# A change to a kernel

A Trainium2 kernel in raw Bass. Each change is traced through the code before it is run; then its result is given, and at the end why.

## The inputs

From the reference program:

~~~python
kernel_name = 'mk_seq_preln_d2_jaxref_r8_9b059a'
~~~

The reference program's inputs, by name, type and shape:

~~~text
L0_attn_x: bfloat16 [1, 2048, 256]
L0_attn_W_qkv: bfloat16 [256, 768]
L0_attn_b_qkv: bfloat16 [768]
L0_attn_W_out: bfloat16 [256, 256]
L0_attn_b_out: bfloat16 [256]
L0_ffn_router_w: float32 [2048, 256]
L0_ffn_router_b: float32 [2048]
L0_ffn_expert_w: float32 [8, 256, 256]
L0_ffn_expert_b: float32 [8, 256]
L1_attn_d_kv_w: float32 [64, 256]
L1_attn_d_kv_b: float32 [64]
L1_attn_u_k_w: float32 [2048, 64]
L1_attn_u_k_b: float32 [2048]
L1_attn_u_v_w: float32 [2048, 64]
L1_attn_u_v_b: float32 [2048]
L1_attn_d_q_w: float32 [64, 256]
L1_attn_d_q_b: float32 [64]
L1_attn_u_q_w: float32 [2048, 64]
L1_attn_u_q_b: float32 [2048]
L1_attn_qr_w: float32 [1024, 64]
L1_attn_qr_b: float32 [1024]
L1_attn_out_w: float32 [256, 2048]
L1_attn_out_b: float32 [256]
L1_ffn_SU_ug: float32 [256]
L1_ffn_SU_dp: float32 [1024]
L1_ffn_Wscale_ug: float32 [2048]
L1_ffn_Wscale_dp: float32 [256]
L1_ffn_W_up: float32 [1024, 256]
L1_ffn_W_gate: float32 [1024, 256]
L1_ffn_W_down: float32 [256, 1024]
~~~

## The kernel

This version passes the check below. Parts that the changes do not touch are left out, as marked.

~~~python
from contextlib import ExitStack
import concourse.bass as bass
from concourse import mybir
F32 = mybir.dt.float32
BF16 = mybir.dt.bfloat16
F32R = mybir.dt.float32r
ACT = mybir.ActivationFunctionType
ALU = mybir.AluOpType
AX_X = mybir.AxisListType.X
P = 128
BANK = 512
EPS = 1e-5
MASKED = -1e30
class Signal:
    def __init__(self, sem):
        self.sem, self.n, self.trip, self.per = sem, 0, None, 0
    def by(self, ins, step=1):
        ins.then_inc(self.sem, step)
        self.n += step
        return self.n
    def lift(self, eng):
        eng.sem_inc(self.sem, 1)
        self.n += 1
    def wait(self, eng, n=None):
        n = self.n if n is None else n
        eng.wait_ge(self.sem, n if self.trip is None else self.trip * self.per + n)
    def enter(self, trip, per):
        self.trip, self.per, self.start = trip, per, self.n
    def leave(self, trips):
        assert self.n - self.start == self.per, (self.n - self.start, self.per)
        self.n, self.trip = self.start + trips * self.per, None
def decoder_two_layers(nc, x_in, wq0, bq0, wk0, bk0, wv, bv, wout, bout, rwT, rb, ewT, eb,
# ... lines 33 to 35 left out
    T, D = x_in.shape[1], x_in.shape[2]
    NT, KD, NB = T // P, D // P, T // BANK
    NH = 16
    HD = 16
    E, O = 8, D
    C = 64
    DH = 128
    INTER = wupT.shape[1]
    NI = INTER // P
    pe, dve, act, pool, sp = nc.tensor, nc.vector, nc.scalar, nc.gpsimd, nc.sync
    top = ExitStack()
    def sb(ctx, name, shape, dt=F32):
        return ctx.enter_context(nc.sbuf_tensor(name, shape, dt))
    def signal(name):
        return Signal(top.enter_context(nc.semaphore(name)))
    with top:
        psS = top.enter_context(nc.psum_tensor("psS", [P, 4 * BANK], F32))
        psT = [top.enter_context(nc.psum_tensor(f"psT{i}", [P, BANK], F32)) for i in range(2)]
        psO = top.enter_context(nc.psum_tensor("psO", [P, BANK], F32))
        psP = top.enter_context(nc.psum_tensor("psP", [P, BANK], F32))
# ... lines 56 to 70 left out
        s_lg = signal("s_lg")
        s_lc = signal("s_lc")
        s_gap = signal("s_gap")
        s_sig = signal("s_sig")
        s_ex = signal("s_ex")
        s_mix = signal("s_mix")
# ... lines 77 to 80 left out
        def link(ins):
            s_dve.by(ins)
            s_dve.wait(dve)
        def load(sig, dst, src, eng=None):
            sig.by((eng or sp).dma_start(dst, src), 16)
        def broadcast(src):
            return src.partition_broadcast(P)
        ident = sb(top, "ident", [P, P])
        identb = sb(top, "identb", [P, P], BF16)
        x2 = sb(top, "x2", [P, NT, D])
# ... lines 91 to 94 left out
        def layernorm(x, h):
# ... lines 96 to 100 left out
            link(ins)
            s_ln.by(dve.tensor_scalar(rstd[:, :], mv[:, :, 1], EPS, None, ALU.add))
            s_ln.wait(act)
            s_sq.by(act.activation(rstd[:, :], rstd[:, :], ACT.Sqrt))
            s_sq.wait(dve)
            link(dve.reciprocal(rstd[:, :], rstd[:, :]))
            for t in range(NT):
                s_h.by(dve.tensor_scalar(h[:, t, :], x[:, t, :], mv[:, t, 0:1], rstd[:, t:t + 1],
                                         ALU.subtract, ALU.mult))
        def to_features(h, hT, idn, dt):
            per = 4 if dt == F32 else 8
# ... lines 112 to 114 left out
            for g in range(len(jobs) // per):
                bank = psT[g % 2][:, :] if dt == F32 else psTb[g % 2]
                freed[g % 2][0].wait(pe, freed[g % 2][1])
                for n, (t, k) in enumerate(jobs[g * per:(g + 1) * per]):
# ... lines 119 to 123 left out
                if g % 2:
                    s_mm.wait(act)
                    freed[1] = (s_eva, s_eva.by(act.copy(dst, bank[:, 0:per * P])))
                else:
                    s_mm.wait(dve)
# ... lines 129 to 137 left out
        with ExitStack() as L:
# ... lines 139 to 142 left out
            PAIRS, W = NH // 2, HD + 1
# ... lines 144 to 161 left out
            PT = sb(L, "PT0", [P, 2, 4 * 3 * BANK + 10 * P], BF16)
# ... lines 163 to 180 left out
            link(dve.tensor_copy(maskb[:, :], maskf[:, :]))
            dve.tensor_scalar(bq_f[:, :], bq_b[:, :], HD ** -0.5, None, ALU.mult)
            dve.tensor_copy(bk_f[:, :], bk_b[:, :])
            dve.memset(nmp[:, :], 0.0)
# ... lines 185 to 189 left out
            for t in range(NT):
                bank = (psO, psP)[t % 2]
                s_ev.wait(pe, freed[t % 2])
                for k in range(KD):
# ... lines 194 to 197 left out
                freed[t % 2] = s_ev.by(dve.tensor_tensor(vtok[:, t, :, 0:HD], bank[:, 0:D].rearrange("p (h d) -> p h d", d=HD),
                                                         bv_s[:, :].rearrange("p (h d) -> p h d", d=HD), ALU.add))
            s_ev.wait(pe)
            s_ev.wait(pool)
# ... lines 202 to 223 left out
            def own_steps():
                for sig in (s_wp, s_vp, s_sh):
                    sig.wait(pool)
            def take_pair(slot):
                s_pq.wait(pool)
                s_qk0.wait(pool)
                flat = lambda a: a.rearrange("p k a n -> p k (a n)")
                for dst, src in ((wq_p[:, :, :], flat(wq_s[:, :, slot, :])), (wk_p[:, :, :], flat(wk_s[:, :, slot, :])),
                                 (b_p[:, 0:1], bq_f[:, slot]), (b_p[:, 1:2], bk_f[:, slot])):
                    own_steps()
                    s_wp.by(pool.tensor_copy(dst, src))
            def project(c, what, par):
# ... lines 236 to 240 left out
                for k in range(KD):
                    ins = pe.matmul(psP[:, :], w[:, k, :], hAT[:, k, cols], start=(k == 0), stop=(k == KD - 1))
                s_pq.by(ins)
                s_pq.wait(act)
                (s_qc, s_sb)[what].wait(act)
                if what == 1:
                    s_qk0.by(act.activation(kT[:, par, cols], psP[:, :], ACT.Identity, bias=b_p[:, 1:2], scale=1.0))
                else:
                    for h, rows in enumerate(half):
                        s_qk0.by(act.activation(qA[rows, c % 2, h, :], psP[rows, :], ACT.Identity, bias=b_p[rows, 0:1],
                                                scale=HD ** -0.5))
            def maxima(c, par, after, par_after):
                ready = s_qk0.n
                n = 0
                for r in range(4):
                    for h in range(2):
                        for j in range(c + 1):
                            w = BANK if j < c else (r + 1) * P
                            x = tok["bankA"]
                            bank = psT[x]
                            tok["bankA"] = 1 - x
                            s_ma.wait(pe, tok["freeA"][x])
# ... lines 263 to 269 left out
                            if n == 0:
                                s_nx.wait(dve)
                            s_ma.by(dve.tensor_reduce(pm[:, h, r, j:j + 1], bank[:, 0:w], AX_X, ALU.max))
                            tok["freeA"][x] = s_ma.n
                            n += 1
                            if n == 2 and tok["unfinished"] is not None:
                                finish_shift()
                            if n == 3:
# ... lines 278 to 283 left out
                s_nx.by(dve.tensor_reduce(nmp[:, :].rearrange("p (h c) -> p h c", h=2)[:, :, 32:36],
                                          pm[:, :, :, 0:c + 1], AX_X, ALU.max, negate=True))
                tok["unfinished"] = c
            def finish_shift():
                c, tok["unfinished"] = tok["unfinished"], None
                cols = slice(c * BANK, (c + 1) * BANK)
                s_nx.wait(pe)
                s_qk0.wait(pe)
                s_ns.wait(pe)
                s_nt.by(pe.transpose(psP[:, :].bitcast(BF16)[:, 0:P], nmp[:, :], identb[:, :]))
                s_nt.wait(dve)
                s_sh.wait(dve)
                s_ns.by(dve.tensor_copy(nmT[:, :], psP[:, :].bitcast(BF16)[:, 0:P]))
                s_sb.wait(dve, tok["used"][c])
                s_qk0.wait(dve, tok["q_at"][c])
# ... lines 299 to 301 left out
                for h, rows in enumerate((slice(32, 64), slice(96, P))):
                    own_steps()
                    s_sh.by(pool.tensor_tensor(qB[rows, h, cols].rearrange("p (r q) -> p r q", r=4),
                                               nmT[rows, None, :].broadcast_to([32, 4, P]), blocks[rows, :, :], ALU.mult))
                tok["shift"][c] = s_sh.n
            def exponentials0(par, c, h, u):
# ... lines 308 to 312 left out
                for job in lists:
# ... lines 314 to 319 left out
                    for m, off, r in job:
                        w = BANK - r * P
                        at_bank = psS[:, x * BANK + off - start:x * BANK + off - start + w]
                        diag = m >= 4 * c
                        ins = pe.matmul(at_bank, kT[:, par, m * P:(m + 1) * P],
# ... lines 325 to 331 left out
                    s_pb.wait(act, tok["pb"][b])
                    s_eb.by(act.activation(PT[:, b, start:start + width], psS[:, x * BANK:x * BANK + width], ACT.Exp))
                    yield
            def weighted(pair, par, c, h, u, done):
# ... lines 336 to 341 left out
                for r in range(4):
                    for m in range(4 * c + r + 1):
                        off = place.get(m, m * BANK) + r * P
                        ins = pe.matmul(psO[:, r * W:(r + 1) * W], PT[:, b, off:off + P], v_p[:, par, m, h, :],
                                        start=(m == 0), stop=(m == 4 * c + r))
                    if r < 3:
# ... lines 348 to 351 left out
                s_no.wait(act)
                s_ob.by(act.copy(sums[:, h, 4 * c:4 * c + 4, :], psO[:, 0:4 * W].rearrange("p (r w) -> p r w", w=W)))
                if c == 3:
                    s_ob.wait(dve)
                    link(dve.reciprocal(rs[:, h, :], sums[:, h, :, HD]))
                    s_no.by(dve.tensor_tensor(ctx0[:, :, bass.ds((pair * 2 + h) * HD, HD)], sums[:, h, :, 0:HD],
                                              rs[:, h, :, None].broadcast_to([P, NT, HD]), ALU.mult))
            tok = {"bankA": 0, "freeA": [s_ma.n - 1, s_ma.n], "bankB": 0, "unfinished": None,
                   "used": [s_sb.n] * 4, "shift": [0] * 4, "pb": [s_pb.n - 1, s_pb.n], "q_at": [s_qk0.n] * 4}
            take_pair(slice(0, 1))
# ... lines 362 to 369 left out
            tok["shift"] = [s_sh.n - 4, s_sh.n - 2, s_sh.n, 0]
            with nc.Fori(0, PAIRS // 2) as two:
                for sig, per in per_trip0.items():
                    sig.enter(two, per)
                tok["used"] = [s_sb.n] * 4
                waiting, u = iter(()), 0
                for par in range(2):
                    pair = two * 2 + par
                    s_pb.wait(pool)
                    own_steps()
                    s_vp.by(pool.tensor_copy(v_p[:, par, :, :, :], vtok[:, :, bass.ds(pair * 2, 2), :]))
                    take_pair(bass.ds(pair + 1, 1))
                    def ahead():
                        yield from maxima(3, par, 0, 1 - par)
                        for c in range(3):
                            yield from maxima(c, 1 - par, c + 1, 1 - par)
# ... lines 386 to 388 left out
                    for c in range(4):
                        for h in range(2):
                            for q, _ in enumerate(exponentials0(par, c, h, u)):
                                if job >= 3:
                                    next(steps, None)
                                job += 1
                                if q >= 1:
                                    next(waiting, None)
                                next(steps, None)
                                if q == 2 * c + 1:
                                    for _ in waiting:
                                        pass
                            waiting = weighted(pair, par, c, h, u, s_eb.n)
                            u += 1
                    for _ in steps:
                        pass
                finish_shift()
                for _ in waiting:
                    pass
                for sig in per_trip0:
                    sig.leave(PAIRS // 2)
            s_no.wait(pe)
            for k in range(KD):
                for g in range(NT // 8):
                    s_ev.wait(pe)
                    for m in range(8):
                        ins = pe.transpose(psTb[0][:, m * P:(m + 1) * P], ctx0[:, g * 8 + m, k * P:(k + 1) * P], identb[:, :])
                    s_mm.by(ins)
                    s_mm.wait(dve)
                    s_ev.by(dve.tensor_copy(ctx0T[:, k, g * 8 * P:(g + 1) * 8 * P], psTb[0]))
            s_ev.wait(pe)
            freed = [s_ev.n] * 2
            for t in range(NT):
                bank = (psO, psP)[t % 2]
                s_ev.wait(pe, freed[t % 2])
                for k in range(KD):
                    ins = pe.matmul(bank[:, 0:D], ctx0T[:, k, t * P:(t + 1) * P], wout_s[:, k, :],
                                    start=(k == 0), stop=(k == KD - 1))
                s_mm.by(ins)
                s_mm.wait(dve)
                link(dve.tensor_tensor(x2[:, t, :], bank[:, 0:D], bout_s[:, :], ALU.add))
                freed[t % 2] = s_ev.by(dve.tensor_tensor(x1[:, t, :], x2[:, t, :], x1[:, t, :], ALU.add))
            s_ev.wait(dve)
            nc.all_engine_barrier()
        with ExitStack() as L:
            hB = sb(L, "hB", [P, NT, D], BF16)
            hBT = sb(L, "hBT", [P, KD, T], BF16)
            EO = E * O
            wf = sb(L, "wf", [P, KD, EO])
            bf = sb(L, "bf", [1, EO])
            rw3 = [sb(L, f"rw{s}", [P, KD, EO], BF16) for s in range(3)]
            ew3 = [sb(L, f"ew{s}", [P, KD, EO], BF16) for s in range(3)]
            b3 = [sb(L, f"b3{s}", [1, 2, EO], BF16) for s in range(3)]
            onesb = sb(L, "onesb", [1, P], BF16)
            Lg = sb(L, "Lg", [P, E, O])
            hi4 = sb(L, "hi4", [P, 4, O])
            lo4 = sb(L, "lo4", [P, 4, O])
            tmp = sb(L, "tmp", [P, 2, O])
            gap = sb(L, "gap", [P, O])
            w12 = sb(L, "w12", [P, 2, O], BF16)
            sel = sb(L, "sel", [P, E, 2, O], BF16)
            csum = sb(L, "csum", [P, E])
            def split3(dst, src):
                for s in range(3):
                    link(dve.tensor_copy(dst[s], src))
                    if s < 2:
                        link(dve.tensor_tensor(src, src, dst[s], ALU.subtract))
            link(dve.memset(onesb[:, :], 1.0))
            for q, (w, b, parts) in enumerate(((rwT, rb, rw3), (ewT, eb, ew3))):
                s_dve.wait(sp)
                load(s_load1, wf[:, :, :], w.rearrange("(k p) n -> p k n", p=P))
                load(s_load1, bf[:, :], b)
                s_load1.wait(dve)
                split3([p[:, :, :] for p in parts], wf[:, :, :])
                split3([p[:, q, :] for p in b3], bf[:, :])
            s_dve.wait(pe)
            layernorm(x1, hB)
            to_features(hB, hBT, identb[:, :], BF16)
            def products(bank, t, parts, q, cols):
                for s in range(3):
                    for k in range(KD):
                        pe.matmul(bank, hBT[:, k, t * P:(t + 1) * P], parts[s][:, k, cols],
                                  start=(s == 0 and k == 0), stop=False)
                for s in range(3):
                    ins = pe.matmul(bank, onesb[:, :], b3[s][:, q, cols], start=False, stop=(s == 2))
                return ins
            def logits(t):
                s_lc.wait(pe)
                for j in range(4):
                    s_lg.by(products(psS[:, j * BANK:(j + 1) * BANK], t, rw3, 0, slice(j * BANK, (j + 1) * BANK)))
            def experts(t):
                s_mix.wait(pe)
                for j, bank in enumerate((psT[0], psT[1], psO, psP)):
                    s_ex.by(products(bank[:, :], t, ew3, 1, slice(j * BANK, (j + 1) * BANK)))
            logits(0)
            for t in range(NT):
                experts(t)
                s_mix.wait(act)
                for j in range(4):
                    s_lg.wait(act, 4 * t + j + 1)
                    s_lc.by(act.copy(Lg[:, 2 * j:2 * j + 2, :], psS[:, j * BANK:(j + 1) * BANK].rearrange("p (e o) -> p e o", o=O)))
                s_lc.wait(dve)
                if t + 1 < NT:
                    logits(t + 1)
                dve.tensor_tensor(hi4[:, :, :], Lg[:, 0:4, :], Lg[:, 4:8, :], ALU.max)
                link(dve.tensor_tensor(lo4[:, :, :], Lg[:, 0:4, :], Lg[:, 4:8, :], ALU.min))
                dve.tensor_tensor(tmp[:, :, :], hi4[:, 0:2, :], hi4[:, 2:4, :], ALU.min)
                link(dve.tensor_tensor(lo4[:, 0:2, :], lo4[:, 0:2, :], lo4[:, 2:4, :], ALU.max))
                link(dve.tensor_tensor(hi4[:, 0:2, :], hi4[:, 0:2, :], hi4[:, 2:4, :], ALU.max))
                link(dve.tensor_tensor(lo4[:, 0:2, :], lo4[:, 0:2, :], tmp[:, :, :], ALU.max))
                dve.tensor_tensor(tmp[:, 0, :], hi4[:, 0, :], hi4[:, 1, :], ALU.min)
                link(dve.tensor_tensor(lo4[:, 0, :], lo4[:, 0, :], lo4[:, 1, :], ALU.max))
                link(dve.tensor_tensor(hi4[:, 3, :], hi4[:, 0, :], hi4[:, 1, :], ALU.max))
                link(dve.tensor_tensor(lo4[:, 3, :], lo4[:, 0, :], tmp[:, 0, :], ALU.max))
                s_gap.by(dve.tensor_tensor(gap[:, :], hi4[:, 3, :], lo4[:, 3, :], ALU.subtract))
                s_gap.wait(act)
                act.activation(w12[:, 0, :], gap[:, :], ACT.Sigmoid)
                s_sig.by(act.activation(w12[:, 1, :], gap[:, :], ACT.Sigmoid, scale=-1.0))
                best = hi4[:, 3:4, :].broadcast_to([P, E, O])
                second = lo4[:, 3:4, :].broadcast_to([P, E, O])
                dve.tensor_tensor(sel[:, :, 0, :], Lg[:, :, :], best, ALU.is_equal)
                link(dve.tensor_tensor(sel[:, :, 1, :], Lg[:, :, :], second, ALU.is_equal))
                s_sig.wait(dve)
                dve.tensor_tensor(sel[:, :, 0, :], sel[:, :, 0, :], w12[:, 0:1, :].broadcast_to([P, E, O]), ALU.mult)
                link(dve.tensor_tensor(sel[:, :, 1, :], sel[:, :, 1, :], w12[:, 1:2, :].broadcast_to([P, E, O]), ALU.mult))
                link(dve.tensor_reduce(csum[:, :], sel[:, :, :, :].rearrange("p e s o -> p e (s o)"), AX_X, ALU.add))
                for e in range(E):
                    bank = (psT[0], psT[1], psO, psP)[e // 2]
                    s_ex.wait(dve, 4 * t + e // 2 + 1)
                    prev = x1[:, t, :] if e == 0 else x2[:, t, :]
                    ins = dve.scalar_tensor_tensor(out=x2[:, t, :], in0=bank[:, (e % 2) * O:(e % 2 + 1) * O],
                                                   scalar=csum[:, e:e + 1], in1=prev, op0=ALU.mult, op1=ALU.add)
                    if e < E - 1:
                        link(ins)
                s_mix.by(ins)
            s_mix.wait(dve)
            nc.all_engine_barrier()
        first_layer.close()
        with ExitStack() as L:
            SLOTS = NH + 1
            SCALE = float(DH + C) ** -0.5
            latent, rotary = slice(C, 2 * C), slice(0, C)
            lat_hi = sb(L, "lat_hi", [P, T], F32R)
            lat_lo = sb(L, "lat_lo", [P, T], F32R)
            kv_both = sb(L, "kv_both", [P, NT, 2 * C], F32R)
            BT = sb(L, "BT", [P, SLOTS, D])
            fold_hi = sb(L, "fold_hi", [C, SLOTS, C], F32R)
            fold_lo = sb(L, "fold_lo", [C, SLOTS, C], F32R)
            beta = sb(L, "beta", [P, SLOTS])
            qr_hi = [sb(L, f"qr_hi{r}", [P, SLOTS, C], F32R) for r in range(2)]
            qr_lo = [sb(L, f"qr_lo{r}", [P, SLOTS, C], F32R) for r in range(2)]
            br = [sb(L, f"br{r}", [P, SLOTS]) for r in range(2)]
            trig = sb(L, "trig", [P, 2, T])
            for half in (rotary, latent):
                load(s_load3, trig[half, :, :], c_trig.rearrange("r p n -> p r n"))
            for r, src in enumerate((br1, br2)):
                for half in (rotary, latent):
                    load(s_load3, br[r][half, 0:NH], src)
            with ExitStack() as N:
                outw_s = sb(N, "outw_s", [P, NH, D])
                uv_s = sb(N, "uv_s", [P, NH, C])
                buv_s = sb(N, "buv_s", [P, NH])
                outb_s = sb(N, "outb_s", [P, D])
                blat_s = sb(N, "blat_s", [P, 1])
                dlat_s = sb(N, "dlat_s", [P, KD, P])
                load(s_load2, dlat_s[:, :, :], dlatT.rearrange("(k p) n -> p k n", p=P))
                load(s_load2, blat_s[:, :], blat)
                load(s_load2, outw_s[:, :, :], outwT.rearrange("(h p) n -> p h n", p=P))
                load(s_load2, uv_s[:, :, :], uv.rearrange("(h p) n -> p h n", p=P))
                load(s_load2, buv_s[:, :], buv)
                load(s_load2, outb_s[:, :], broadcast(outb))
                s_load2.wait(pe)
                s_load2.wait(dve)
                hC = sb(N, "hC", [P, NT, D])
                hCT = sb(N, "hCT", [P, KD, T])
                latf_s = sb(N, "latf", [P, T])
                latf = latf_s[:, :]
                layernorm(x2, hC)
                to_features(hC, hCT, ident[:, :], F32)
                for j in range(NB):
                    for k in range(KD):
                        ins = pe.matmul(psS[:, j * BANK:(j + 1) * BANK], dlat_s[:, k, :], hCT[:, k, j * BANK:(j + 1) * BANK],
                                        start=(k == 0), stop=(k == KD - 1))
                s_mm.by(ins)
                s_mm.wait(dve)
                link(dve.tensor_scalar(latf, psS[:, :], blat_s[:, 0:1], None, ALU.add))
                link(dve.tensor_copy(lat_hi[:, :], latf))
                link(dve.tensor_tensor(lat_lo[:, :], latf, lat_hi[:, :].bitcast(F32), ALU.subtract))
                s_dve.wait(pe)
                for g in range(NT // 4):
                    s_ev.wait(pe)
                    for m in range(4):
                        ins = pe.transpose(psT[0][:, m * P:(m + 1) * P], latf[:, (4 * g + m) * P:(4 * g + m + 1) * P], ident[:, :])
                    s_mm.by(ins)
                    s_mm.wait(dve)
                    kv = psT[0][:, :].rearrange("p (m c) -> p m c", c=P)[:, :, C:2 * C]
                    link(dve.tensor_copy(kv_both[:, 4 * g:4 * g + 4, 0:C], kv))
                    s_ev.by(dve.tensor_tensor(kv_both[:, 4 * g:4 * g + 4, C:2 * C], kv,
                                              kv_both[:, 4 * g:4 * g + 4, 0:C].bitcast(F32), ALU.subtract))
                for h in range(NH):
                    s_ev.wait(pe)
                    s_mm.by(pe.matmul(psO[0:C, 0:D], uv_s[:, h, :], outw_s[:, h, :], start=True, stop=True))
                    s_mm.wait(dve)
                    dve.tensor_copy(BT[0:C, h + 1, :], psO[0:C, 0:D])
                    s_ev.by(dve.tensor_copy(BT[C:2 * C, h + 1, :], psO[0:C, 0:D]))
                link(dve.memset(BT[:, 0, :], 0.0))
                for h in range(NH):
                    ins = pe.matmul(psP[:, 0:D], buv_s[:, h:h + 1].broadcast_to([P, P]), outw_s[:, h, :],
                                    start=(h == 0), stop=(h == NH - 1))
                s_mm.by(ins)
                s_mm.wait(dve)
                link(dve.tensor_tensor(outb_s[:, :], psP[:, 0:D], outb_s[:, :], ALU.add))
                for t in range(NT):
                    ins = dve.tensor_tensor(x2[:, t, :], x2[:, t, :], outb_s[:, :], ALU.add)
                link(ins)
                nc.all_engine_barrier()
            qk_hi = [sb(L, f"qk_hi{b}", [P, 2, T], F32R) for b in range(2)]
            qk_lo = [sb(L, f"qk_lo{b}", [P, 2, T], F32R) for b in range(2)]
            with ExitStack() as N:
# ... lines 608 to 619 left out
                for r in range(2):
                    dve.tensor_scalar(qr_s[r][rotary, :, :], qr_s[r][rotary, :, :], SCALE, None, ALU.mult)
                    link(dve.tensor_scalar(br[r][rotary, 0:NH], br[r][rotary, 0:NH], SCALE, None, ALU.mult))
                    link(dve.tensor_copy(qr_hi[r][:, 0:NH, :], qr_s[r][:, :, :]))
                    link(dve.tensor_tensor(qr_lo[r][:, 0:NH, :], qr_s[r][:, :, :], qr_hi[r][:, 0:NH, :].bitcast(F32), ALU.subtract))
                for g in range(2):
                    bank = psT[g]
                    for m in range(8):
                        ins = pe.matmul(bank[0:C, m * C:(m + 1) * C], uq_s[:, 8 * g + m, :], uk_s[:, 8 * g + m, :],
# ... lines 629 to 633 left out
                    link(dve.tensor_copy(fold_hi[:, heads, :], src))
                    link(dve.tensor_tensor(fold_lo[:, heads, :], src, fold_hi[:, heads, :].bitcast(F32), ALU.subtract))
                for h in range(NH):
                    ins = pe.matmul(psP[0:C, h:h + 1], uk_s[:, h, :], bq_s[:, h:h + 1], start=True, stop=True)
                s_mm.by(ins)
                s_mm.wait(dve)
                link(dve.memset(beta[:, :], 0.0))
                link(dve.tensor_copy(beta[latent, 0:NH], psP[0:C, 0:NH]))
                link(dve.tensor_scalar(beta[latent, 0:NH], beta[latent, 0:NH], SCALE, None, ALU.mult))
                for row in (beta, *br):
                    dve.tensor_copy(row[:, NH:SLOTS], row[:, 0:1])
# ... lines 645 to 674 left out
            for w in (*wr_hi, *wr_lo):
                link(dve.tensor_scalar(w[:, :], ident[:, :], 0.0, None, ALU.mult))
            s_dve.wait(pool)
            for sig, eng in ((s_wt, pool), (s_qk, pool), (s_pj, pe), (s_op, pe), (s_pd, dve), (s_m0, dve), (s_hi, act),
# ... lines 679 to 681 left out
            def take_weights(slot):
# ... lines 683 to 692 left out
                for w, src in ((fh, fold_hi), (fl, fold_lo)):
                    s_wt.wait(pool)
                    s_wt.by(pool.tensor_copy(w[:, :, :], src[:, slot, :].broadcast_to([C, 2, C])))
                s_wt.wait(pool)
                s_wt.by(pool.tensor_copy(beta_h[:, :], beta[:, slot]))
            def project(piece, slot, b):
# ... lines 699 to 704 left out
                if kind < 2:
                    pe.matmul(psP[:, :], wr_lo[kind][:, :], lat_hi[:, cols], start=True, stop=False)
                    pe.matmul(psP[:, :], wr_hi[kind][:, :], lat_lo[:, cols], start=False, stop=False)
                    s_pj.by(pe.matmul(psP[:, :], wr_hi[kind][:, :], lat_hi[:, cols], start=False, stop=True))
                else:
                    pe.matmul(psP[:, :], fl[:, :, :].rearrange("p a n -> p (a n)"), lat_hi[0:C, cols], start=True, stop=False)
                    pe.matmul(psP[:, :], fh[:, :, :].rearrange("p a n -> p (a n)"), lat_lo[0:C, cols], start=False, stop=False)
                    s_pj.by(pe.matmul(psP[:, :], fh[:, :, :].rearrange("p a n -> p (a n)"), lat_hi[0:C, cols], start=False, stop=True))
            def read_piece(piece, slot, b):
                j, kind = divmod(piece, 3)
# ... lines 715 to 718 left out
                if kind < 2:
                    s_pd.by(dve.scalar_tensor_tensor(out=rot[kind][:, :], in0=psP[:, :], scalar=br[kind][:, slot],
                                                     in1=trig[:, kind, cols], op0=ALU.add, op1=ALU.mult))
                else:
                    s_wt.wait(act)
                    act.activation(whole[latent, :], psP[latent, :], ACT.Identity, bias=beta_h[latent, 0:1], scale=SCALE)
                    s_sc.wait(act)
                    s_pa.by(act.activation(qk_hi[b][latent, 0, cols], psP[latent, :], ACT.Identity, bias=beta_h[latent, 0:1],
                                           scale=SCALE))
                if kind == 0:
                    return
# ... lines 730 to 734 left out
                if kind == 1:
                    for m, rows in enumerate((rotary, latent)):
                        hi, lo = qk_hi[b][rotary, m, cols], qk_lo[b][rotary, m, cols]
                        for dst in (hi, whole[rotary, :]):
                            s_qk.wait(pool)
                            s_qk.by(pool.tensor_tensor(dst, rot[0][rows, :], rot[1][rows, :], ALU.add))
                        s_qk.wait(pool)
                        s_qk.by(pool.tensor_tensor(lo, whole[rotary, :], hi.bitcast(F32), ALU.subtract))
                else:
                    s_qk.by(pool.tensor_tensor(qk_lo[b][latent, 0, cols], whole[latent, :],
                                               qk_hi[b][latent, 0, cols].bitcast(F32), ALU.subtract))
                tok["read"][eng] = s_qk.n
            tok = {"read": {dve: s_qk.n, act: s_qk.n}}
            def scores(n, j):
                b, i = (n // NT) % 2, n % NT
                q, k = slice(i * P, (i + 1) * P), slice(j * BANK, (j + 1) * BANK)
                bank = psS[:, j * BANK:(j + 1) * BANK]
                s_exp.wait(pe, tok["exp"][j // 2])
                if i == 0 and j == 0:
                    s_qk.wait(pe)
                pe.matmul(bank, qk_lo[b][:, 0, q], qk_hi[b][:, 1, k], start=True, stop=False)
                pe.matmul(bank, qk_hi[b][:, 0, q], qk_lo[b][:, 1, k], start=False, stop=False)
                s_sc.by(pe.matmul(bank, qk_hi[b][:, 0, q], qk_hi[b][:, 1, k], start=False, stop=True))
            def half_max(n, half):
                s_sc.wait(dve)
                s_m0.by(dve.tensor_reduce(pmax[:, half:half + 1], psS[:, half * 2 * BANK:(half + 1) * 2 * BANK], AX_X, ALU.max))
            def row_max(n):
                s_m0.wait(dve)
                s_exp.wait(dve)
                s_nm.by(dve.tensor_reduce(nmax[:, n % 2:n % 2 + 1], pmax[:, 0:2], AX_X, ALU.max, negate=True))
            def exponentials(n, half):
                p = n % 2
                if half == 0:
                    s_nm.wait(act)
                    s_tr.wait(act, tok["tr"])
                    s_rd.wait(act, tok["rd"])
                cols = slice(half * 2 * BANK, (half + 1) * 2 * BANK)
                tok["exp"][half] = s_exp.by(act.activation(prob[:, p, cols], psS[:, cols], ACT.Exp, bias=nmax[:, p:p + 1],
                                                           scale=1.0, accum_out=den[:, p, half:half + 1]))
            def turn(n, g):
                bank = psT[g % 2][:, :]
                s_exp.wait(pe, tok["exp_now"][g // 2])
                s_lo.wait(pe, tok["lo"][g % 2])
                for m in range(4):
                    ins = pe.transpose(bank[:, m * P:(m + 1) * P], prob[:, n % 2, (4 * g + m) * P:(4 * g + m + 1) * P],
                                       ident[:, :])
                tok["turned"][g] = s_tr.by(ins)
            def high(g):
                s_tr.wait(act, tok["turned"][g])
                s_pv.wait(act, tok["pv"][g])
                tok["hi"][g] = s_hi.by(act.copy(probT[:, 4 * g:4 * g + 4, 0:P],
                                                psT[g % 2][:, :].rearrange("p (m q) -> p m q", q=P)))
            def low(g):
                s_hi.wait(dve, tok["hi"][g])
                src = psT[g % 2][:, :].rearrange("p (m q) -> p m q", q=P)
                tok["lo"][g % 2] = tok["low"][g] = s_lo.by(
                    dve.tensor_tensor(probT[:, 4 * g:4 * g + 4, P:2 * P], src,
                                      probT[:, 4 * g:4 * g + 4, 0:P].bitcast(F32), ALU.subtract))
            def context(g):
                s_lo.wait(pe, tok["low"][g])
                if g == 0:
                    s_ct.wait(pe)
                for m in range(4 * g, 4 * g + 4):
                    ins = pe.matmul(psO[:, 0:2 * P], kv_both[:, m, :], probT[:, m, :], start=(m == 0), stop=(m == NT - 1))
                tok["pv"][g] = s_pv.by(ins)
            def invert(n):
                p = n % 2
                s_exp.wait(dve, tok["exp_now"][1])
                link(dve.reduce_sum(den[:, p, 2:3], den[:, p, 0:2], AX_X))
                tok["rd"] = s_rd.by(dve.reciprocal(rden[:, p:p + 1], den[:, p, 2:3]))
            def take_context():
                s_pv.wait(dve)
                s_op.wait(dve)
                s_ct.by(dve.tensor_reduce(cT[:, :], psO[:, 0:2 * P].rearrange("p (s q) -> p q s", s=2), AX_X, ALU.add))
            def output(n, slot):
                i, p = n % NT, n % 2
                s_ct.wait(pe)
                s_pd.wait(pe)
                s_pa.wait(pe)
                s_op.by(pe.matmul(psP[:, 0:D], cT[:, :], BT[:, slot, :].rearrange("p a n -> p (a n)"), start=True, stop=True))
                s_op.wait(act)
                s_rd.wait(act)
                s_ac.wait(act)
                s_aa.by(act.activation(part[:, :], psP[:, 0:D], ACT.Copy, scale=rden[:, p:p + 1]))
                s_aa.wait(pool)
                s_qk.wait(pool)
                s_wt.wait(pool)
                s_ac.wait(pool)
                s_ac.by(pool.tensor_tensor(x2[:, i, :], x2[:, i, :], part[:, :], ALU.add))
            def step(n, this, before, nxt):
                i = n % NT
                piece = i - 1 if 1 <= i <= 12 else None
                tok["exp_now"], tok["tr"] = list(tok["exp"]), s_tr.n
                low(2)
# ... lines 829 to 848 left out
                high(2)
                if piece is not None:
                    project(piece, nxt, (n // NT + 1) % 2)
                    read_piece(piece, nxt, (n // NT + 1) % 2)
# ... lines 853 to 862 left out
            for piece in range(12):
                project(piece, first, 0)
                read_piece(piece, first, 0)
            for bank in psT:
                s_ct.by(dve.memset(bank[:, :], 0.0))
            for part_of in range(2):
                s_lo.by(dve.tensor_scalar(probT[:, :, part_of * P:(part_of + 1) * P], ident[:, None, :].broadcast_to([P, NT, P]),
                                          0.0, None, ALU.mult))
            s_rd.by(dve.memset(rden[:, :], 0.0))
# ... lines 872 to 887 left out
            PER_TILE = {s_sc: NB, s_exp: 2, s_nm: 1, s_pv: 4, s_dve: 1, s_tr: 4, s_m0: 2, s_hi: 4, s_lo: 4, s_rd: 1, s_ct: 1,
                        s_op: 1, s_aa: 1, s_ac: 1}
            PER_HEAD = {s_wt: 11, s_pj: 3 * NB, s_pd: 2 * NB, s_pa: NB, s_qk: 7 * NB}
# ... lines 891 to 907 left out
        with ExitStack() as L:
# ... lines 909 to 935 left out
            def minus(a, b):
                return bin(a & b).count("1") % 2
# ... lines 938 to 958 left out
            for c in range(NB):
                toks = slice(c * BANK, (c + 1) * BANK)
                for m in range(NI):
                    b = m % 2
                    up, gate = psS[:, (2 * b) * BANK:(2 * b + 1) * BANK], psS[:, (2 * b + 1) * BANK:(2 * b + 2) * BANK]
                    s_lc.wait(pe, max(s_lc.n - 1, 0))
                    for u, bank in enumerate((up, gate)):
                        for k in range(KD):
                            ins = pe.matmul(bank, wugH[:, u, k, m * P:(m + 1) * P], hDT[:, k, toks],
                                            start=(k == 0), stop=(k == KD - 1))
                    s_lg.by(ins)
                    s_lg.wait(act)
                    s_lc.wait(act, max(s_lc.n - 1, 0))
                    s_sig.by(act.activation(sg[:, b, :], gate, ACT.Silu, scale=wsc[:, 1, m:m + 1]))
                    s_sig.wait(dve)
                    if m == 0:
                        s_ex.wait(dve)
                    s_lc.by(dve.scalar_tensor_tensor(out=y[:, m, :], in0=up, scalar=wsc[:, 0, m:m + 1], in1=sg[:, b, :],
                                                     op0=ALU.mult, op1=ALU.mult))
                s_lc.wait(pe)
                for q in range(BANK // P):
                    t = c * (BANK // P) + q
                    bank = (psO, psP)[t % 2]
                    s_mix.wait(pe, max(s_mix.n - 1, 0))
                    for m in range(NI):
                        ins = pe.matmul(bank[:, 0:D], y[:, m, q * P:(q + 1) * P], wdnH[:, m, :], start=(m == 0), stop=(m == NI - 1))
                    s_ex.by(ins)
                    s_ex.wait(dve)
                    if t >= 2:
                        s_store.wait(dve)
                    s_mix.by(dve.tensor_tensor(ot[:, t % 2, :], bank[:, 0:D], x2[:, t, :], ALU.add))
                    s_mix.wait(sp)
                    s_store.by(sp.dma_start(out[0, t * P:(t + 1) * P, :], ot[:, t % 2, :]), 16)
            s_store.wait(sp)
def kernel(**inputs):
# ... lines 994 to 997 left out
    T, D = a["L0_attn_x"].shape[1:]
    NH, HD, C, DH, E = 16, 16, 64, 128, 8
# ... lines 1000 to 1052 left out
    for name, v in lay.items():
        v = np.ascontiguousarray(v)
        arrays[f"in_{name}"] = v
        args.append(nc.dram_tensor(f"in_{name}", v.shape, mybir.dt.from_np(v.dtype), kind="ExternalInput").ap())
    out = nc.dram_tensor("out_x", (1, T, D), F32, kind="ExternalOutput").ap()
# ... lines 1058 to 1061 left out
~~~

## The check

Each version is built for the chip and then run in the instruction-level simulator with its race detector on. The run must end, and the outputs must be finite and agree with the reference within bounds. A version can fail by a data race, a semaphore race, a deadlock, NaN or inf, wrong values, a read of memory that it has not written, or a refusal by the build. The simulator fills memory that was never written with NaN and refuses most reads of bytes that still belong to an earlier tile.

## Change 1, to the kernel above

~~~diff
--- before.py
+++ after.py
@@ -440,14 +440,22 @@
             ew3 = [sb(L, f"ew{s}", [P, KD, EO], BF16) for s in range(3)]
             b3 = [sb(L, f"b3{s}", [1, 2, EO], BF16) for s in range(3)]
             onesb = sb(L, "onesb", [1, P], BF16)
-            Lg = sb(L, "Lg", [P, E, O])
+            Lg = sb(L, "Lg", [P, 2, E, O])
             hi4 = sb(L, "hi4", [P, 4, O])
             lo4 = sb(L, "lo4", [P, 4, O])
             tmp = sb(L, "tmp", [P, 2, O])
+            two = sb(L, "two", [P, 2, 2, O])
             gap = sb(L, "gap", [P, O])
-            w12 = sb(L, "w12", [P, 2, O], BF16)
-            sel = sb(L, "sel", [P, E, 2, O], BF16)
-            csum = sb(L, "csum", [P, E])
+            w12 = sb(L, "w12", [P, 2, 2, O], BF16)
+            sel = sb(L, "sel", [P, 2, E, 2, O], BF16)
+            unused = sb(L, "unused", [P, 2 * O], BF16)
+            csum = sb(L, "csum", [P, 2, E])
+            scaled = sb(L, "scaled", [P, E // 2, O])
+            s_e2 = signal("s_e2")
+            s_mu = signal("s_mu")
+            s_cs = signal("s_cs")
+            s_xs = signal("s_xs")
+            s_mp = signal("s_mp")
             def split3(dst, src):
                 for s in range(3):
                     link(dve.tensor_copy(dst[s], src))
@@ -476,51 +484,101 @@
                 s_lc.wait(pe)
                 for j in range(4):
                     s_lg.by(products(psS[:, j * BANK:(j + 1) * BANK], t, rw3, 0, slice(j * BANK, (j + 1) * BANK)))
+            def take_logits(t):
+                s_e2.wait(act)
+                s_mu.wait(act)
+                for j in range(4):
+                    s_lg.wait(act, 4 * t + j + 1)
+                    s_lc.by(act.copy(Lg[:, t % 2, 2 * j:2 * j + 2, :],
+                                     psS[:, j * BANK:(j + 1) * BANK].rearrange("p (e o) -> p e o", o=O)))
             def experts(t):
                 s_mix.wait(pe)
+                s_xs.wait(pe)
                 for j, bank in enumerate((psT[0], psT[1], psO, psP)):
                     s_ex.by(products(bank[:, :], t, ew3, 1, slice(j * BANK, (j + 1) * BANK)))
-            logits(0)
-            for t in range(NT):
-                experts(t)
-                s_mix.wait(act)
-                for j in range(4):
-                    s_lg.wait(act, 4 * t + j + 1)
-                    s_lc.by(act.copy(Lg[:, 2 * j:2 * j + 2, :], psS[:, j * BANK:(j + 1) * BANK].rearrange("p (e o) -> p e o", o=O)))
-                s_lc.wait(dve)
-                if t + 1 < NT:
-                    logits(t + 1)
-                dve.tensor_tensor(hi4[:, :, :], Lg[:, 0:4, :], Lg[:, 4:8, :], ALU.max)
-                link(dve.tensor_tensor(lo4[:, :, :], Lg[:, 0:4, :], Lg[:, 4:8, :], ALU.min))
+            def best_pairs(t):
+                Lt = Lg[:, t % 2, :, :]
+                s_lc.wait(dve, 4 * t + 4)
+                dve.tensor_tensor(hi4[:, :, :], Lt[:, 0:4, :], Lt[:, 4:8, :], ALU.max)
+                link(dve.tensor_tensor(lo4[:, :, :], Lt[:, 0:4, :], Lt[:, 4:8, :], ALU.min))
                 dve.tensor_tensor(tmp[:, :, :], hi4[:, 0:2, :], hi4[:, 2:4, :], ALU.min)
                 link(dve.tensor_tensor(lo4[:, 0:2, :], lo4[:, 0:2, :], lo4[:, 2:4, :], ALU.max))
+            def best_two(t):
+                b = t % 2
+                best, second = two[:, b, 0, :], two[:, b, 1, :]
                 link(dve.tensor_tensor(hi4[:, 0:2, :], hi4[:, 0:2, :], hi4[:, 2:4, :], ALU.max))
                 link(dve.tensor_tensor(lo4[:, 0:2, :], lo4[:, 0:2, :], tmp[:, :, :], ALU.max))
                 dve.tensor_tensor(tmp[:, 0, :], hi4[:, 0, :], hi4[:, 1, :], ALU.min)
                 link(dve.tensor_tensor(lo4[:, 0, :], lo4[:, 0, :], lo4[:, 1, :], ALU.max))
-                link(dve.tensor_tensor(hi4[:, 3, :], hi4[:, 0, :], hi4[:, 1, :], ALU.max))
-                link(dve.tensor_tensor(lo4[:, 3, :], lo4[:, 0, :], tmp[:, 0, :], ALU.max))
-                s_gap.by(dve.tensor_tensor(gap[:, :], hi4[:, 3, :], lo4[:, 3, :], ALU.subtract))
+                link(dve.tensor_tensor(best, hi4[:, 0, :], hi4[:, 1, :], ALU.max))
+                link(dve.tensor_tensor(second, lo4[:, 0, :], tmp[:, 0, :], ALU.max))
+                s_sig.wait(dve)
+                s_gap.by(dve.tensor_tensor(gap[:, :], best, second, ALU.subtract))
                 s_gap.wait(act)
-                act.activation(w12[:, 0, :], gap[:, :], ACT.Sigmoid)
-                s_sig.by(act.activation(w12[:, 1, :], gap[:, :], ACT.Sigmoid, scale=-1.0))
-                best = hi4[:, 3:4, :].broadcast_to([P, E, O])
-                second = lo4[:, 3:4, :].broadcast_to([P, E, O])
-                dve.tensor_tensor(sel[:, :, 0, :], Lg[:, :, :], best, ALU.is_equal)
-                link(dve.tensor_tensor(sel[:, :, 1, :], Lg[:, :, :], second, ALU.is_equal))
+                act.activation(w12[:, b, 0, :], gap[:, :], ACT.Tanh, scale=0.5)
+                s_sig.by(act.activation(w12[:, b, 1, :], gap[:, :], ACT.Sigmoid, scale=-1.0))
+                s_gap.wait(pool)
+                s_e2.wait(pool)
+                s_mp.wait(pool)
+                s_cs.wait(pool)
+                s_e2.by(pool.tensor_tensor(sel[:, b, :, 1, :], Lg[:, b, :, :], second[:, None, :].broadcast_to([P, E, O]),
+                                           ALU.is_ge))
+                s_cs.wait(dve)
+                link(dve.tensor_tensor(sel[:, b, :, 0, :], Lg[:, b, :, :], best[:, None, :].broadcast_to([P, E, O]),
+                                       ALU.is_equal))
+            def weigh(t):
+                b = t % 2
                 s_sig.wait(dve)
-                dve.tensor_tensor(sel[:, :, 0, :], sel[:, :, 0, :], w12[:, 0:1, :].broadcast_to([P, E, O]), ALU.mult)
-                link(dve.tensor_tensor(sel[:, :, 1, :], sel[:, :, 1, :], w12[:, 1:2, :].broadcast_to([P, E, O]), ALU.mult))
-                link(dve.tensor_reduce(csum[:, :], sel[:, :, :, :].rearrange("p e s o -> p e (s o)"), AX_X, ALU.add))
+                dve.tensor_tensor(sel[:, b, :, 0, :], sel[:, b, :, 0, :], w12[:, b, 0:1, :].broadcast_to([P, E, O]), ALU.mult)
+                s_e2.wait(dve)
+                s_mu.by(dve.tensor_tensor(sel[:, b, :, 1, :], sel[:, b, :, 1, :], w12[:, b, 1:2, :].broadcast_to([P, E, O]),
+                                          ALU.mult))
+                s_mu.wait(act)
+                s_mix.wait(act)
                 for e in range(E):
-                    bank = (psT[0], psT[1], psO, psP)[e // 2]
+                    s_cs.by(act.activation(unused[:, :], sel[:, b, e, :, :].rearrange("p s o -> p (s o)"), ACT.Copy,
+                                           accum_out=csum[:, b, e:e + 1]))
+            def combine(t):
+                b = t % 2
+                s_cs.wait(dve)
+                for e in range(E // 2):
                     s_ex.wait(dve, 4 * t + e // 2 + 1)
                     prev = x1[:, t, :] if e == 0 else x2[:, t, :]
-                    ins = dve.scalar_tensor_tensor(out=x2[:, t, :], in0=bank[:, (e % 2) * O:(e % 2 + 1) * O],
-                                                   scalar=csum[:, e:e + 1], in1=prev, op0=ALU.mult, op1=ALU.add)
-                    if e < E - 1:
+                    ins = dve.scalar_tensor_tensor(out=x2[:, t, :], in0=psT[e // 2][:, (e % 2) * O:(e % 2 + 1) * O],
+                                                   scalar=csum[:, b, e:e + 1], in1=prev, op0=ALU.mult, op1=ALU.add)
+                    if e < E // 2 - 1:
                         link(ins)
+                s_mp.wait(act)
+                s_cs.wait(act)
+                for e in range(E // 2, E):
+                    bank = (psO, psP)[e // 2 - 2]
+                    s_ex.wait(act, 4 * t + e // 2 + 1)
+                    s_xs.by(act.activation(scaled[:, e - E // 2, :], bank[:, (e % 2) * O:(e % 2 + 1) * O], ACT.Copy,
+                                           scale=csum[:, b, e:e + 1]))
                 s_mix.by(ins)
+                s_mix.wait(pool)
+                for e in range(E // 2):
+                    s_xs.wait(pool, 4 * t + e + 1)
+                    s_mp.wait(pool)
+                    s_e2.wait(pool)
+                    s_mp.by(pool.tensor_tensor(x2[:, t, :], x2[:, t, :], scaled[:, e, :], ALU.add))
+            logits(0)
+            take_logits(0)
+            for t in range(NT + 1):
+                if t < NT:
+                    best_pairs(t)
+                if t >= 1:
+                    experts(t - 1)
+                    weigh(t - 1)
+                if t + 1 < NT:
+                    logits(t + 1)
+                if t < NT:
+                    best_two(t)
+                if t >= 1:
+                    combine(t - 1)
+                if t + 1 < NT:
+                    take_logits(t + 1)
+            s_mp.wait(dve)
             s_mix.wait(dve)
             nc.all_engine_barrier()
         first_layer.close()
~~~

### Trace

1. The hunks in order.
   - Buffers: `Lg`, `w12`, `sel` and `csum` gain a 2-deep slot. `two`, `unused` and `scaled` are new. The new signals are `s_e2`, `s_mu`, `s_cs`, `s_xs` and `s_mp`.
   - `take_logits`: ACT copies psS to `Lg[t%2]`.
   - `experts`: PE also waits on `s_xs`. Banks psT0, psT1, psO, psP.
   - `best_pairs`/`best_two`: best and second go to `two[b]`, Tanh replaces one Sigmoid, and Pool writes `sel` slot 1 with `is_ge`.
   - `weigh`: DVE products, then eight ACT accumulations into `csum[b]`.
   - `combine`: DVE takes psT0/psT1, ACT scales psO/psP into `scaled`, Pool adds into `x2`.
   - Loop: `range(NT + 1)`, software pipelined, with a final `s_mp.wait(dve)`.

2. Space. Four 512-column banks hold EO, so O = 256; T = 2048, NT = 16, KD = 2. In KiB: hB 8, hBT 8, wf 16, bf 8, rw3 24, ew3 24, b3 24, onesb 0.25, Lg 16, hi4 4, lo4 4, tmp 2, two 4, gap 1, w12 2, sel 16, unused 1, scaled 4, csum 64 bytes. That is about 166.3. With x2 16, x1 16 (taken as fp32) and the two identities 0.75, the sum is about 199.1, against about 208 usable by the Trainium skill's SBUF page. Lines 91 to 94 are left out; layernorm's visible `mv` and `rstd` are small. The printed part leaves nearly 9 KiB.

3. Arithmetic of the weights. Slot 0 holds `is_equal` best times tanh(g/2) = sigmoid(g) - sigmoid(-g). Slot 1 holds `is_ge` second, true for best and second, times sigmoid(-g). Best gets sigmoid(g) and second gets sigmoid(-g). The max/min results are exact copies of logits, so the comparisons match. With gap 0 each tied expert gets 0.5. The bf16 rounding is of the same order as before. The values hold.

4. First trips. `logits(0)` gives s_lg 4 and `take_logits(0)` gives s_lc 4. At t=0 `best_pairs` waits `s_lc.wait(dve, 4 * t + 4)` = 4. `logits(1)` waits s_lc 4 before overwriting psS, giving s_lg 8. `best_two(0)` sends s_gap to 1, s_sig to 1 and s_e2 to 1. `take_logits(1)` waits s_lg 5..8, which exist. At t=1: `experts(0)` gives s_ex 4, `weigh(0)` gives s_mu 1 and s_cs 8, `combine(0)` gives s_mix 1, s_xs 4 and s_mp 4.

5. Could an engine wait for something issued later? Every default wait takes `self.n`, a count already emitted. The explicit ones, s_lg 4t+j+1, s_lc 4t+4, s_ex 4t+e//2+1 and s_xs 4t+e+1, name increments emitted earlier in program order. `s_mix.by(ins)` attaches to the e=3 DVE instruction after the ACT code is emitted, but that ACT code waits on s_mp, s_cs and s_ex, never on this s_mix. The ACT loop does not rebind `ins`. No cycle forms.

6. Is `Lg` overwritten too early? At t=5, `take_logits(6)` writes slot 0, last read for tile 4. `s_e2.wait(act)` is 6, covering Pool's tile 4 comparison. `s_mu.wait(act)` is 5, from `weigh(4)`, later on DVE than the tile 4 `is_equal`, which was itself linked. The slot is free.

7. `two[b]`, `gap`, `w12`. For t=5 DVE rewrites `two[1]`, read by Pool for tile 3; `weigh(3)` at t=4 waited s_e2 4. `s_sig.wait(dve)` = 5 frees `gap`. ACT writes `w12[1]` after s_gap 6, while DVE's reads of it in `weigh(3)` come before that increment with several linked operations between. In `best_two`, hi4/lo4/tmp follow the old chain; the split after `best_pairs` falls behind a linked instruction, and `combine` and `weigh` touch none of the three.

8. `sel`. Pool waits s_gap, s_e2, s_mp and s_cs 8t before writing slot 1, so ACT's reads for t-2 are over. DVE waits s_cs before slot 0. Pool and DVE write interleaved but disjoint rows of 256 elements. `weigh` multiplies slot 0 after the linked `is_equal`, and slot 1 after `s_e2.wait(dve)` = t+1. `s_mu` on the second product follows the first on DVE's FIFO; the old chain relied on the same form of increment after an unlinked predecessor. Closed by `s_mu.wait(act)`.

9. `csum`. Does ACT overwrite slot b while DVE reads it? `weigh(t)` has `s_mix.wait(act)` = t, covering `combine(t-1)` and so t-2. Read after write: `s_cs.wait(dve)` and `s_cs.wait(act)` at 8(t+1). ACT's own scale reads for t-2 are older on its FIFO and separated by the later s_mu, whose DVE chain reaches them through `take_logits`' s_lc and `best_pairs`. Covered.

10. `unused` is written by eight ACTIVATEs without a wait between them, and nobody reads it. The Trainium skill's PSUM page gives ScalarE a strict FIFO queue, and the vector page's stale case is read-after-write only. It does not say outright that two writes from one ScalarE land in order. The bytes cannot affect a result; only a detector that flags same-engine write-after-write would object. This remains a residual doubt.

11. PSUM. `experts(t)` waits s_mix t (DVE finished psT of t-1) and s_xs 4t (ACT finished psO/psP). In `combine(t)`, DVE reads psT0/psT1 after s_ex 4t+1 and 4t+2; ACT reads `(psO, psP)[e // 2 - 2]`, indices 0,0,1,1, after 4t+3 and 4t+4. No two engines share a bank. The first `experts(0)` meets zero counts, after `to_features`' evictions; its ending is left out, and logits already depended on hBT being complete.

12. `x2` and `scaled`. DVE links e=0..2, and e=3 carries s_mix. Pool waits `s_mix.wait(pool)` = t+1 and each add waits its own s_mp, so the cores and the chain are ordered. `s_mp.wait(act)` = 4t protects `scaled` from being rewritten while Pool reads it.

13. Legality. Pool touches SBUF only. ACT.Copy with an AP scale exists in `output`. `accum_out` goes to fp32 `csum`, so it is no low-precision sum. `second[:, None, :]` indexes an access pattern with None, a form already used on handles. The name `two` replaces the Fori variable after its last printed use.

14. Last trips. At t=15 there is no `logits(16)` or `take_logits(16)`. At t=16 `experts(15)`, `weigh(15)` and `combine(15)` run, ending at s_mix 16, s_lc 64, s_lg 64, s_mp 64. `s_mp.wait(dve)` and the barrier guard layer two's reads of `x2`. The later feed-forward waits use `s_lc.n - 1` and `s_mix.n - 1`, and those totals are unchanged. Each semaphore here has a single incrementing engine, so no wait can be met by a foreign increment.

15. Weighing. No fault was found. The riskiest real access is ACT rewriting `Lg[(t+1)%2]`, closed by `s_e2.wait(act)` with `s_mu.wait(act)`. The remaining doubts are the unwaited writes to `unused` and the left-out space. The forecast is a pass.

Verdict before the run: it passes the check (chance of passing: 80 in 100).

### Result

The version was refused by the build.

~~~text
AssertionError: tensor_tensor on nc.gpsimd: is_ge with in0 dt.float32, in1 dt.float32 and out dt.bfloat16 has no Pool-engine datapath: with a floating-point out the Pool engine runs only pow, or add, subtract and mult on floating-point inputs (neuron-cc: NCC_IBIR766 "the Pool engine only supports pow/add/subtract/mult for float TensorTensor", or NCC_IXCG966 / NCC_IXCG083 when in0 is a 32- or 64-bit integer); use nc.vector.tensor_tensor
  line 1116, in kernel: decoder_two_layers(nc, *args, out)
  line 576, in decoder_two_layers: best_two(t)
  line 524, in best_two: s_e2.by(pool.tensor_tensor(sel[:, b, :, 1, :], Lg[:, b, :, :], second[:, None, :].broadcast_to([P, E, O]),
~~~

## Trying a fix

The message names `best_two`: on `nc.gpsimd`, `is_ge` with fp32 in0 (`Lg`), fp32 in1 (`second`) and bf16 out (`sel`) has no datapath. With a floating-point out, Pool runs only pow, or add, subtract and mult on floating-point inputs. The change put the slot 1 comparison on Pool in the `s_e2.by(pool.tensor_tensor(...))` line. The build stops at the first `best_two(t)`, so no synchronisation has been judged yet. The repair can give Pool a legal operation, and must still deliver a 0/1 selection times `w12[:, b, 1:2, :]`. Pool can subtract `second` from `Lg`. `weigh` already rewrites slot 1 on DVE, and can compare with 0 and multiply there in one instruction. This keeps Pool's share, the buffers and every count. The other printed Pool `tensor_tensor` calls use add, subtract or mult.

~~~diff
--- before.py
+++ after.py
@@ -523,5 +523,5 @@
                 s_cs.wait(pool)
                 s_e2.by(pool.tensor_tensor(sel[:, b, :, 1, :], Lg[:, b, :, :], second[:, None, :].broadcast_to([P, E, O]),
-                                           ALU.is_ge))
+                                           ALU.subtract))
                 s_cs.wait(dve)
                 link(dve.tensor_tensor(sel[:, b, :, 0, :], Lg[:, b, :, :], best[:, None, :].broadcast_to([P, E, O]),
@@ -532,6 +532,7 @@
                 dve.tensor_tensor(sel[:, b, :, 0, :], sel[:, b, :, 0, :], w12[:, b, 0:1, :].broadcast_to([P, E, O]), ALU.mult)
                 s_e2.wait(dve)
-                s_mu.by(dve.tensor_tensor(sel[:, b, :, 1, :], sel[:, b, :, 1, :], w12[:, b, 1:2, :].broadcast_to([P, E, O]),
-                                          ALU.mult))
+                s_mu.by(dve.scalar_tensor_tensor(out=sel[:, b, :, 1, :], in0=sel[:, b, :, 1, :], scalar=0.0,
+                                                 in1=w12[:, b, 1:2, :].broadcast_to([P, E, O]),
+                                                 op0=ALU.is_ge, op1=ALU.mult))
                 s_mu.wait(act)
                 s_mix.wait(act)
~~~

Pool now runs a permitted subtract. Equal logits give zero, and rounding a nonzero difference of ordinary size to bf16 keeps its sign, so `is_ge` with 0.0 selects the same experts. Accesses, waits, semaphore counts and space are unchanged. New risks are the immediate `scalar=0.0`, not printed elsewhere in this call, and a fault hidden until now, chiefly the unwaited ACT writes to `unused`. A pass is more likely than not. Chance of passing: 77 in 100.

The patched version failed with a data race.

~~~text
RaceCondition: Single-core race (core 0)
WRITE(unused) without proper synchronization with prior op WRITE(unused) which is Activation instruction #518, but this WRITE is only synchronized with Activation instructions through #517.
Prior Instruction I-5282 : ACT Activation wait:S[s_mix]>=0 out=[dt.bfloat16@unused_set:[[512, 128], [1, 512]], dt.float32@csum_set:[[16, 128], [1, 1]]] in=[dt.bfloat16@sel_set:[[8192, 128], [1, 512]], 0, 1, 0] func=ActivationFunctionType.Copy  update:S[s_cs]++1
Current Instruction I-5283 : ACT Activation out=[dt.bfloat16@unused_set:[[512, 128], [1, 512]], dt.float32@csum_set+1:[[16, 128], [1, 1]]] in=[dt.bfloat16@sel_set+512:[[8192, 128], [1, 512]], 0, 1, 0] func=ActivationFunctionType.Copy  update:S[s_cs]++1
~~~

### A second try, on top of the first

The Pool refusal is gone: the build passed and the simulator ran, so the first cause was right. Another fault, hidden by the refusal, now shows: the residual doubt of step 10. I-5282 and I-5283 are the first two of the eight ACTIVATEs in `weigh`. They write `csum` entries 0 and 1, but each writes the whole of `unused`. The first carries the loop's preceding wait on `s_mix` at 0. The second has none, so it is synchronized only through Activation #517, while the prior write is #518. The change's `unused[:, :]` output line brings this in. Each write must wait for the one before it, also the first against the previous tile's eighth. The eight already increment `s_cs`, so `s_cs.wait(act)` inside the loop supplies this without a new count or buffer.

~~~diff
--- before.py
+++ after.py
@@ -538,4 +538,5 @@
                 s_mix.wait(act)
                 for e in range(E):
+                    s_cs.wait(act)
                     s_cs.by(act.activation(unused[:, :], sel[:, b, e, :, :].rearrange("p s o -> p (s o)"), ACT.Copy,
                                            accum_out=csum[:, b, e:e + 1]))
~~~

For entry e the wait names 8t + e, a count made by earlier ACTIVATEs alone, so it can always be met and orders all writes to `unused`. Counts and space stay as they were. Rewrites of `scaled`, `csum`, `w12` and `Lg` are already separated by chains through Pool or DVE. What remains is a later race or a value error that this stop hid, for instance in `combine`; a pass is likely. Chance of passing: 86 in 100.

The patched version passed the check.

The run confirms the waits on `s_cs`: the check passes, though the patched version was not run on a chip. The patch cures the fault for the check by ordering the eight writes to `unused`. At e = 0 it adds nothing new, since `combine(t - 1)` already holds `s_cs.wait(act)`. Nothing reads `unused`, so the order of these writes cannot change an output: this last patch satisfies the race check and mends no value. A separate row of `unused` for each e is another possible mend, untested.

## Why change 1 failed

The deciding rule comes from the builder's message: with a floating-point output, Pool's `tensor_tensor` runs only pow, or add, subtract and mult on floating-point inputs, and so no comparison. Before the change the comparison with the second-best logit stood on `dve`, which protected it. The refusal does not depend on any wait.

The first try's run showed a second rule: the race detector wants a wait between two ScalarE writes to the same bytes, even where nothing reads them. It does not ask this of every engine: the matmuls in `products` write one PSUM bank in turn on TensorE with no wait between them, and pass. The old code reduced `sel` into `csum` with one DVE `tensor_reduce` and had no scratch output to rewrite.

On a chip. The build refuses this version, so no program exists and nothing reaches a chip.

The trace in hindsight. Step 13 went wrong. It says "Pool touches SBUF only" and passes the new Pool operands on memory alone, without checking the pair of engine and ALU operation. The printed kernel gave a warning: every printed Pool `tensor_tensor` in it uses `ALU.add`, `ALU.subtract` or `ALU.mult`, while `is_equal` stood on `dve`. Step 3 had already named `is_ge` for slot 1 but tested only its arithmetic.

Step 10 found the second fault and named the kind of detector that would object, but left it as a doubt. Step 15 then weighed it too lightly in forecasting a pass, and its "No fault was found" and its list of remaining doubts missed the Pool operation. The build stopped before that doubt could be tested; the first try's run reached it, and the patched version waits on `s_cs` before each of these writes.

To carry over. When a change moves an elementwise instruction from VectorE to Pool or alters its ALU operation there, check that operation with its input and output dtypes; with a floating-point output, Pool's `tensor_tensor` accepts only pow, or add, subtract and mult on floating-point inputs. To pass this check, order repeated ScalarE writes to one scratch buffer by a wait, even with no reader.
